# A change to a kernel

A Trainium2 kernel in raw Bass. Each change is traced through the code before it is run; then its result is given, and at the end why.

## The inputs

From the reference program:

~~~python
kernel_name = 'mk_gnn_preln_d2_gnn_r8_c03c21'
~~~

The reference program's inputs, by name, type and shape:

~~~text
x: float32 [50000, 16]
src: int32 [850000]
dst: int32 [850000]
edge_attr_3: float32 [850000, 3]
edge_attr_48: float32 [850000, 48]
edge_type_6: int32 [850000]
L0_gnn_W: float32 [5, 8, 8]
L0_gnn_Bv: float32 [5, 8]
L1_gnn_fc0_w1: float32 [48, 48]
L1_gnn_fc0_b1: float32 [48]
L1_gnn_fc0_w2: float32 [48, 320]
L1_gnn_fc0_b2: float32 [320]
L1_gnn_fc1_w1: float32 [48, 48]
L1_gnn_fc1_b1: float32 [48]
L1_gnn_fc1_w2: float32 [48, 320]
L1_gnn_fc1_b2: float32 [320]
L1_gnn_bn0_gs: float32 [16]
L1_gnn_bn0_bs: float32 [16]
L1_gnn_bn0_gv: float32 [4]
L1_gnn_bn1_gs: float32 [16]
L1_gnn_bn1_bs: float32 [16]
~~~

## The kernel

This version passes the check below. Parts that the changes do not touch are left out, as marked.

~~~python
from contextlib import ExitStack
import numpy as np
import concourse.bass as bass
from concourse import mybir
F32 = mybir.dt.float32
I32 = mybir.dt.int32
F16 = mybir.dt.float16
BF16 = mybir.dt.bfloat16
ALU = mybir.AluOpType
ACT = mybir.ActivationFunctionType
AX = mybir.AxisListType.X
RMAX = bass.bass_isa.ReduceOp.max
P = 128
TPG = 8
GPT = 4
EPT = 2 * GPT
EPG = P * TPG
HALF = EPG // 2
REPL = 4
EPS = 1e-5
NS, NV, SH = 16, 4, 3
H = 48
WN = NS * NS + NS * NV
NT = 5
L0 = 8 * NS
SH_AT, DST_AT, GATE_AT, S_AT, ONE_AT, VEC_AT, ATTR_AT, ROW = 1, 4, 5, 9, 25, 26, 26, 74
TURN_AT = 2 * ROW - 128
SUM_W = 1 + NV * SH + NS
LO = 10
MAGIC = 1.5 * 2.0 ** 23
FAR = 2.0 ** 20
# ... lines 32 to 37 stand in the diff
def build(nc, N, NG, x, src_cols, dst_cols, typ_cols, vec_cols, dst_row, attr, attr_rows, turn_no,
          ident, code, spare, columns, fixed, node_mask, copy_mask, w_l0, b_l0, w1, b1, w2a, w2b,
          gs0, bs0, gv0, gs1, bs1, out):
    K = x.shape[1] // NS
# ... lines 42 to 46 left out
    TURNS = NG // GPT
    BODIES = NG // EPT
    PG = NG // PIECES
    W8 = PG * TPG
    XW = K * NS
    NB = K // 4
    HB = LO * LO
    NBI = max(NB, LO)
    NH = 2 * NG
    HCAP = NH + NB + 2
# ... lines 57 to 62 stand in the diff
    z_tab = dram("z_tab", (NP0 * NT, L0))
    z_idx = dram("z_idx", (P, TT), I32)
    side0 = dram("side0", (P, NG * 2 * TPG))
    side = dram("side", (P, NG * SIDE))
    rows_d = dram("rows_d", ((HCAP + 1) * HALF, ROW))
    bin_d = dram("bin_d", (16 * P,), I32)
# ... lines 69 to 75 left out
    with ExitStack() as ctx:
        def sb(name, shape, dt=F32):
            return ctx.enter_context(nc.sbuf_tensor(name, shape, dt))
        def sem(name):
            return ctx.enter_context(nc.semaphore(name))
        xs = sb("xs", [P, XW])
        TW = max(K * TAB, 8192)
        T_all = sb("T", [P, TW])
        T = T_all[:, 0:K * TAB]
# ... lines 85 to 88 left out
        ones = sb("ones", [P, P])
# ... lines 90 to 103 left out
        bin_sb = sb("bin_sb", [1, 16 * P], I32)
# ... lines 105 to 107 left out
        zero = sb("zero", [P, ZW])
        tri = sb("tri", [P, 2 * P], BF16)
# ... lines 110 to 116 stand in the diff
        for n in (NFIX, TPG * HB, HB, HB, 2 * HB, HB, 2 * NB, 16 * HB, max(16, LO),
                  HB + 2, TPG * HB):
# ... lines 119 to 121 left out
        fixed_sb, cnt8, tot, need, incl, begin, run0, older, gbin, zrow, spread = views
        hot = T_all[:, NFIX:NFIX + LO * W8].bitcast(BF16).rearrange("p (h e l) -> p h e l", h=2, l=LO)
        at, views = 0, []
        for n in (2 * P, NBI, 4 * P, 16, TPG * LO):
# ... lines 126 to 131 stand in the diff
        older = older.rearrange("p (j b) -> p j b", j=16)
        gbin_f, gbin = gbin[:, 0:LO], gbin[:, 0:16].bitcast(I32)
        zrow = zrow.bitcast(I32)
        def carve(sizes):
            views, at = [], 0
            for n in sizes:
                views.append(arena[:, at:at + n])
                at += n
            assert at <= ARENA, at
            return views
        duo = ctx.enter_context(nc.psum_tensor("duo", [P, 2, 512], F32))
        banks = [duo[:, 0, :], duo[:, 1, :]]
        pair = ctx.enter_context(nc.psum_tensor("pair", [P, 2, 512], F32))
        banks += [pair[:, 0, :], pair[:, 1, :]]
        wide = [ctx.enter_context(nc.psum_tensor(f"wide{i}", [P, 2, 512], F32)) for i in range(2)]
# ... lines 147 to 162 left out
        def link(ins):
            chain[0] += 1
            ins.then_inc(c, 1)
            nc.vector.wait_ge(c, chain[0])
# ... lines 167 to 192 left out
        laid_out, bin_out, rows_zeroed = sem("laid_out"), sem("bin_out"), sem("rows_zeroed")
# ... lines 194 to 201 left out
        through = [W8, W8, W8, 3 * W8, 5 * W8, 2 * W8, W8, PG, EPG, EPG // 2, 2 * W8, 8]
# ... lines 203 to 206 left out
            def __init__(b, views):
                b.src, b.dst, b.typ, b.vec, b.side, b.side0, b.zi, b.turn, b.drow, b.rel16, b.hl, b.stat = views
                b.src, b.dst, b.typ, b.zi = (t.bitcast(I32) for t in (b.src, b.dst, b.typ, b.zi))
                b.drow, b.rel16 = b.drow.bitcast(I32), b.rel16.bitcast(BF16)
                b.hl = b.hl.rearrange("p (h e) -> p h e", h=2)
                b.first, b.wide = b.stat[:, 4:5].bitcast(I32), b.stat[:, 5:6].bitcast(I32)
# ... lines 213 to 222 left out
        ui0 = v[6].bitcast(I32).rearrange("p (s t) -> p s t", s=GPT)
        tmp0 = v[7]
# ... lines 225 to 233 stand in the diff
        hT = v[4].rearrange("p (s e) -> p s e", s=2)
# ... lines 235 to 249 stand in the diff
        bxg = v[1].rearrange("p (s t c) -> p s t c", s=GPT, t=TPG)
# ... lines 251 to 255 left out
        bhot = v[6].bitcast(BF16).rearrange("p (s t n) -> p s t n", s=2, t=TPG)
# ... lines 257 to 270 stand in the diff
        node_sq = v[3].bitcast(BF16).rearrange("p (t n) -> p t n", t=TPG - min(SUM_DVE))
# ... lines 272 to 276 left out
        class EdgeLoop:
            def __init__(r, name, n):
# ... lines 279 to 334 left out
        class SumLoop:
            def __init__(r):
                r.ld = [sem(f"sum_ld{s}") for s in range(GPT)]
                r.hot = sem("sum_hot")
                r.squared = sem("sum_squared")
                r.hot_too = sem("sum_hot_too")
                r.vec = sem("sum_vec")
                r.rest = sem("sum_rest")
                r.parted = sem("sum_parted")
# ... lines 344 to 350 stand in the diff
            sp.dma_start(xs[:, :], x).then_inc(x_in, 16)
# ... lines 352 to 427 left out
            def feed():
                R = RA
                def turn(it, u):
                    g = it * EPT + u * GPT
                    own = slice(u * GPT, (u + 1) * GPT)
                    sp.wait_ge(R.inputs_free, g + GPT)
                    sp.wait_ge(R.side_free, g + GPT)
                    sp.dma_start(ea[:, own, :], attr[bass.ds(it * 2 + u, 1), :, :].rearrange("a p (s e) -> p (a s) e", s=GPT)
                                 ).then_inc(R.ld_rest[u], 16)
                    sp.dma_start(drow16[:, own, :], rel16[bass.ds(g * EPG, GPT * EPG)].partition_broadcast(P)
                                 ).then_inc(R.ld_rest[u], 16)
                    sp.dma_start(sd[:, own, :], side[:, bass.ds(g * SIDE, GPT * SIDE)]).then_inc(R.ld_rest[u], 16)
                    sp.dma_start(dst_in[:, own, :], dst_cols[:, bass.ds(g * TPG, GPT * TPG)]).then_inc(R.ld_rest[u], 16)
                    sp.dma_start(attr_in[:, own, :, :], attr_rows[bass.ds(it * 2 + u, 1), :, :].rearrange(
                        "a p (s t c) -> p (a s) t c", s=GPT, t=TPG)).then_inc(R.ld_rest[u], 16)
# ... lines 443 to 463 stand in the diff
                        g = it * GPT + s
                        if not first:
                            sp.wait_ge(R.vec_terms, g - (GPT - 1))
# ... lines 467 to 490 stand in the diff
            feed()
# ... lines 492 to 502 left out
        def _(pool):
# ... lines 504 to 599 left out
            def edges():
# ... lines 601 to 615 left out
                def body(it, last):
                    for s in range(EPT):
                        g = it * EPT + s
                        if s % GPT == 0:
                            wide = pool.value_load(wide_turn[0:1, bass.ds(it * 2 + (s // GPT + 1), 1)], min_val=0, max_val=1)
                        if not (last and s + 3 >= EPT):
                            hand_over(g + 3, (s + 3) % EPT, wide)
                        put_rows(R, g, s)
                wide = pool.value_load(wide_turn[0:1, 0:1], min_val=0, max_val=1)
# ... lines 625 to 629 left out
                body(BODIES - 1, True)
                for s in range(GPT):
# ... lines 632 to 640 stand in the diff
                                       ALU.mult).then_inc(R.vec, 1)
                def rest(g, s):
                    pool.wait_ge(R.vec, g + 1)
                    pool.tensor_tensor(srow[:, s, 1, :, S_AT:S_AT + SW], srow[:, s, 0, :, S_AT:S_AT + SW], supper[:, s, 0], ALU.subtract
                                       ).then_inc(R.rest, 1)
                def last(g, s):
                    pool.wait_ge(R.rest, g + 1)
                    pool.tensor_tensor(srow[:, s, 2, :, S_AT:S_AT + SW], srow[:, s, 1, :, S_AT:S_AT + SW], supper[:, s, 1], ALU.subtract
# ... lines 649 to 655 stand in the diff
                            pool.wait_ge(R.added, 2 * g + h)
                        own = node_sum[:, bass.ds(at * (4 * SW), 4 * SW)]
                        pool.tensor_tensor(own, own, node_new[:, s % 2, h, :], ALU.add).then_inc(R.added, 1)
                def body(it, first):
                    for s in range(GPT):
                        g = it * GPT + s
                        vectors(g, s, it)
                        if not (first and s < 3):
                            add(g - 3, (s - 3) % GPT, first)
                        rest(g, s)
                        last(g, s)
# ... lines 667 to 671 left out
                end = last_turn * GPT + (GPT - 1)
                for i in range(3):
                    add(end - 2 + i, (GPT - 3 + i), False)
            def back():
                R = RB
                turns = pool.value_load(sum_turns[0:1, 0:1], min_val=TURNS - 2, max_val=STURNS - 2) + 2
# ... lines 678 to 684 stand in the diff
                        for t in range(TPG):
                            gather(bxg[:, s, t, 0:TAB], s_tab, brow[:, s, t, DST_AT:DST_AT + 1].bitcast(I32), R.gathered[s])
# ... lines 687 to 701 left out
        def _(pe):
# ... lines 703 to 772 left out
            def edges():
# ... lines 774 to 802 left out
                def weights(g, s, k, first=False):
# ... lines 804 to 806 left out
                    for j in range(2):
                        half = slice(64 * j, 64 * j + 64)
# ... lines 809 to 815 stand in the diff
                        weights(g, s, 0, f)
                        weights(g, s, 1, f)
# ... lines 818 to 823 stand in the diff
                        weights(g, s, 3)
                pe.wait_ge(stage_set_up, 1)
                pick(0, 0)
# ... lines 827 to 838 stand in the diff
                        pe.wait_ge(R.hot, g + 1)
                        pe.wait_ge(R.hot_too, g + 1)
                        pe.wait_ge(R.parted, g + 1)
                        if not first:
                            pe.wait_ge(R.joined, g - (GPT - 1))
                        for h in range(2):
                            for m in range(4):
                                for t in range(4):
                                    last = pe.matmul(sides[s][:, h, m * 3 * SW:(m + 1) * 3 * SW], node_hot[:, s, 4 * h + t, m * P:(m + 1) * P],
                                                     supper[:, s, :, 4 * h + t, :],
                                                     start=t == 0, stop=t == 3)
                        last.then_inc(R.summed, 1)
# ... lines 851 to 854 left out
            def back():
# ... lines 856 to 862 stand in the diff
                        last = pe.matmul(banks[1][:, k * P:(k + 1) * P], both, ident_sb[:, :], start=True, stop=True)
# ... lines 864 to 890 left out
                def body(it, first, last):
                    for s in range(GPT):
                        g = it * GPT + s
                        f = first and s == 0
                        weights(g, s, 0, f)
                        weights(g, s, 1, f)
                        if not (last and s == GPT - 1):
                            hidden(g + 1, (s + 1) % GPT)
                        if not (last and s + 2 >= GPT):
                            turn_attr(g + 2, (s + 2) % GPT, it + (s + 2) // GPT)
                        weights(g, s, 2)
                        weights(g, s, 3)
                        if not f:
                            nodes(g - 1, (s - 1) % GPT, first and s < 3)
# ... lines 905 to 925 left out
        def _(act):
# ... lines 927 to 956 left out
# ... lines 957 to 965 stand in the diff
            def clear_bin(b):
                clear_rows(act.value_load(zrow[0:1, bass.ds(b, 1)], min_val=0, max_val=DUMP * HALF))
# ... lines 968 to 1002 left out
            def edges():
# ... lines 1004 to 1021 left out
                def put_row(g, s, it):
                    act.wait_ge(R.ld_rest[s // GPT], R.rest * it + R.rest)
                    wait_past(act, R.scattered[s % GPT], 16 * TPG * (it * 2 + s // GPT))
                    own = M[:, s % GPT, :, :]
# ... lines 1026 to 1028 left out
                    act.copy(own[:, :, ATTR_AT:ROW], attr_in[:, s, :, :]).then_inc(R.row_put, 1)
                def copy_rows(g, s):
                    act.wait_ge(R.picked, g + 1)
# ... lines 1032 to 1038 stand in the diff
                        ahead, turn = (s + 1) % EPT, it + (s + 1) // EPT
                        more = not (last and s == EPT - 1)
                        put_row(g, s, it)
                        if more:
                            squares(g + 1, ahead, turn, 0)
                            relu(g + 1, ahead, f)
                            squares(g + 1, ahead, turn, 4)
                        if not (last and s + 2 >= EPT):
# ... lines 1047 to 1052 stand in the diff
                act.sem_inc(R.side_free, EPT)
# ... lines 1054 to 1056 left out
                hot_bins(0, 0, True)
# ... lines 1058 to 1071 stand in the diff
                        last = act.activation(node_sq[:, t - n, :], ids512[:, :], ACT.Square, scale=-1.0, bias=srow[:, s, 0, t, 0:1])
                    last.then_inc(R.squared, 1)
                    act.wait_ge(R.squared, g + 1)
# ... lines 1075 to 1078 left out
                def body(it, first):
                    for s in range(GPT):
                        hot_nodes(it * GPT + s, s, it, first)
# ... lines 1082 to 1085 left out
            def back():
                R = RB
                last_turn = act.value_load(sum_turns[0:1, 0:1], min_val=TURNS - 2, max_val=STURNS - 2) + 1
                def copy_attr(g, s, first=False):
# ... lines 1090 to 1092 left out
                    act.copy(bea[:, s % 2, :], banks[1][:, :]).then_inc(R.ea_copied, 1)
                def relu(g, s, first=False):
                    act.wait_ge(R.hid, g + 1)
                    if not first:
# ... lines 1097 to 1103 stand in the diff
                    last.then_inc(R.squared, 1)
                def hot_nodes(g, s, first):
                    act.wait_ge(R.squared, g + 1)
# ... lines 1107 to 1109 left out
                def body(it, first, last):
                    for s in range(GPT):
                        g = it * GPT + s
                        if not (last and s == GPT - 1):
                            relu(g + 1, (s + 1) % GPT, first and s == 0)
                        squares(g, s, it)
                        if not (last and s + 2 >= GPT):
                            copy_attr(g + 2, (s + 2) % GPT)
                        hot_nodes(g, s, first and s < 2)
# ... lines 1119 to 1132 left out
        def _(dve):
# ... lines 1134 to 1274 left out
            after = incl[:, here]
# ... lines 1276 to 1278 left out
            link(ts(tot, after, -float(DUMP + 1), None, ALU.add))
            link(tt(tot, tot, need, ALU.mult))
# ... lines 1281 to 1293 stand in the diff
                    g = it * GPT + s
                    dve.wait_ge(R.ld_rest[s], R.rest * it + R.rest)
# ... lines 1296 to 1346 left out
            def edges():
# ... lines 1348 to 1368 left out
                def own_run(g, s):
# ... lines 1370 to 1374 left out
                    tt(own_slot.rearrange("p (h t b) -> p h t b", h=2, b=NB),
                       pair[:, :, 0:OHW // 2].rearrange("p h (t b) -> p h t b", b=NB),
                       run0.unsqueeze(2).broadcast_to([P, 2, TPG // 2, NB]), ALU.add).then_inc(R.far, 1)
                    dve.wait_ge(R.far, g + 1)
                    tt(run0[:, 0], run0[:, 0], pair[:, 1, OHW // 2:OHW // 2 + NB], ALU.add).then_inc(R.ran, 1)
                def slot(g, s, it):
# ... lines 1381 to 1405 stand in the diff
                dve.sem_inc(R.inputs_free, EPT)
# ... lines 1407 to 1423 stand in the diff
                        last = ts(node_hot[:, s, t, :], ids512[:, :], srow[:, s, 0, t, 0:1], None, ALU.is_equal)
                    last.then_inc(R.hot, 1)
                def join(g, s, first):
                    dve.wait_ge(R.summed, g + 1)
# ... lines 1428 to 1432 left out
                def body(it, first):
                    for s in range(GPT):
                        hot_nodes(it * GPT + s, s, it, first)
                        if not (first and s < 2):
                            join(it * GPT + (s - 2), (s - 2) % GPT, first)
# ... lines 1438 to 1443 left out
            def back(into):
# ... lines 1445 to 1465 left out
                def reduce_(g, s, k, first):
                    dve.wait_ge(R.prod, 4 * g + k + 1)
                    if k == 0 and not first:
                        dve.wait_ge(R.summed, g - 1)
# ... lines 1470 to 1476 stand in the diff
                        last = ts(bhot[:, s % 2, t, :], ids512[:, :], brow[:, s, t, 0:1], None, ALU.is_equal)
                    last.then_inc(R.hot_dve, 1)
                def rest0(g, s, first):
                    dve.wait_ge(R.red, 4 * g + 4)
                    if not first:
                        dve.wait_ge(R.summed, g - 1)
                    tt(bmsg[:, s % 2, :, 1, :], bmsg[:, s % 2, :, 0, :], bupper[:, s % 2, :, 0, :], ALU.subtract).then_inc(R.rest, 1)
                def rest1(g, s):
# ... lines 1485 to 1491 stand in the diff
                        dve.wait_ge(R.added, 2 * g)
                    red(bnew.rearrange("p h (m c) -> p h m c", m=4),
# ... lines 1494 to 1605 left out
def lay_out(i):
    f = np.float32
    a = {k: np.asarray(v) for k, v in i.items()}
    N, E = a["x"].shape[0], a["src"].shape[0]
    K = -(-N // (P * 8)) * 8
    NP = P * K
    step = EPG * PIECES
    EP = -(-E // step) * step
    NG = EP // EPG
# ... lines 1615 to 1621 left out
    vec = fill(a["edge_attr_3"], 0)
# ... lines 1623 to 1634 left out
        both = np.zeros((P, P), f)
        for j, at in enumerate(rows):
# ... lines 1637 to 1673 left out
    arrays, N, NG, K = lay_out(inputs)
# ... lines 1675 to 1678 left out
    build(nc, N, NG, out=out, **aps)
    r = run_bass_kernel_spmd(nc, [{"in_" + k: v for k, v in arrays.items()}], core_ids=[0])
    return r.results[0]["out_x"].reshape(P * K, NS)[:N]
~~~

## The check

Each version is built for the chip and then run in the instruction-level simulator with its race detector on. The run must end, and the outputs must be finite and agree with the reference within bounds. A version can fail by a data race, a semaphore race, a deadlock, NaN or inf, wrong values, a read of memory that it has not written, or a refusal by the build. The simulator fills memory that was never written with NaN and refuses most reads of bytes that still belong to an earlier tile. The race detector takes semaphore waits and drains, with what follows from them, as order. Queue order serves between TensorE's matmuls and transposes, except in the row-tile case below; on another engine it does not order a compute instruction's write after an earlier compute instruction's read, whatever the distance. It also counts as data races, when nothing orders them, two engines on one PSUM bank and 32-partition quadrant, reads included; two matmuls from different row tiles of one tiling mode into one bank and quadrant; and two Pool instructions in which different Q7 cores both read or both write the same 16 partitions, the cores being counted from each operand's start partition. A wait on an engine's compute instruction covers its earlier compute instructions. Most reads of SBUF or PSUM bytes last written under another tensor's name are refused, padding included.

## Change 1, to the kernel above

~~~diff
--- before.py
+++ after.py
@@ -32,6 +32,8 @@
 SUM_DVE = (6, 5)
 BACK_DVE = 4
 SIDE = 5 * TPG
+EARLY = 512
+HROW = 96
 TAB = NV * SH + NS
 PIECES = 16
 ZW = 1280
@@ -57,6 +59,9 @@
     DUMP = HCAP
     STURNS = (NH + NB + 2 * GPT - 1) // (2 * GPT)
     OHW = TPG * NB
+    EBODY = BODIES - EARLY // EPT
+    ETURNS = EARLY // (2 * GPT)
+    assert EARLY % (2 * EPT) == 0 and 2 * EPT * (EBODY - 1) - NB >= EARLY and EARLY <= 32 * 16
     assert K % 4 == 0 and NB <= HB and 5 * NB <= 512 and HCAP <= 16 * P and (HCAP + 1) * HALF <= FAR
     def dram(name, shape, dt=F32):
         return nc.dram_tensor(name, shape, dt, kind="Internal").ap()
@@ -110,7 +115,7 @@
         bins98 = sb("bins98", [P, NBI])
         ids512 = sb("ids512", [P, 4 * P], F16)
         sum_turns = sb("sum_turns", [P, 2], I32)
-        ARENA = max(26816, K * TAB, 4 * XW)
+        ARENA = max(NB * 4 * SUM_W + 15680, K * TAB, 4 * XW)
         arena = sb("arena", [P, ARENA])
         NFIX = 2 * P + NBI + 4 * P + 16 + TPG * LO
         at, views = 0, []
@@ -126,6 +131,9 @@
             views.append(fixed_sb[:, at:at + n])
             at += n
         tri_f, bins_f, ids_f, gno, tmask = views
+        half_hot = [older[:, 0:4 * 4 * P // 2], zero[:, 0:4 * 4 * P // 2]]
+        half_hot = [v_.bitcast(BF16).rearrange("p (t n) -> p t n", t=4) for v_ in half_hot]
+        half_at = sum((NFIX, TPG * HB, HB, HB, 2 * HB, HB, 2 * NB, 16 * HB, max(16, LO), HB + 2, TPG * HB))
         cnt8 = cnt8.rearrange("p (t b) -> p t b", t=TPG)
         incl = incl.rearrange("p (u b) -> p u b", u=2)
         run0 = run0.rearrange("p (h b) -> p h b", h=2)
@@ -225,9 +233,16 @@
         first_i, first0 = v[8].bitcast(I32), v[9]
         columns_sb = v[10]
         rel0 = v[11]
-        v = carve([EPT * EPG // 2, EPT * EPG // 2, GPT * TPG * 32, 2 * 2 * WN, EPG, EPG, GPT * TPG * ROW, GPT * OHW // 2,
+        SW = SUM_W
+        v = carve([NB * 4 * SW, EPT * EPG // 2, GPT * TPG * 32, 2 * 2 * WN, EPG, EPG, GPT * TPG * ROW,
                    OHW // 2, OHW, TPG, EPT * SIDE, GPT * TPG, EPT * TPG, EPT * TPG * H, EPT * 3 * NS // 2])
-        drow16 = v[0].bitcast(BF16).rearrange("p (s e) -> p s e", s=EPT)
+        node_sum = v[0]
+        at = half_at
+        for n in (EPT * EPG // 2, GPT * OHW // 2, 4 * SW):
+            v.append(T_all[:, at:at + n])
+            at += n
+        assert at <= TW, at
+        drow16 = v[15].bitcast(BF16).rearrange("p (s e) -> p s e", s=EPT)
         ea = v[1].rearrange("p (s e) -> p s e", s=EPT)
         xg = v[2].rearrange("p (s t c) -> p s t c", s=GPT, t=TPG)
         prod = v[3].rearrange("p (s t w) -> p s t w", s=2, t=2)
@@ -235,15 +250,20 @@
         G = v[5].bitcast(BF16).rearrange("p (s e) -> p s e", s=2)
         Mflat = v[6]
         M = Mflat.rearrange("p (s t c) -> p s t c", s=GPT, t=TPG)
-        bin_hot = v[7].bitcast(BF16).rearrange("p (s w) -> p s w", s=GPT)
-        bin_sq = v[8].bitcast(BF16)
-        own_slot = v[9]
-        di = v[10].bitcast(I32)
-        sd = v[11].rearrange("p (s t) -> p s t", s=EPT)
-        ui = v[12].bitcast(I32).rearrange("p (s t) -> p s t", s=GPT)
-        dst_in = v[13].bitcast(I32).rearrange("p (s t) -> p s t", s=EPT)
-        attr_in = v[14].rearrange("p (s t c) -> p s t c", s=EPT, t=TPG)
-        window = v[15].bitcast(BF16).rearrange("p (s c) -> p s c", s=EPT)
+        bin_hot = v[16].bitcast(BF16).rearrange("p (s w) -> p s w", s=GPT)
+        bin_sq = v[7].bitcast(BF16)
+        own_slot = v[8]
+        di = v[9].bitcast(I32)
+        sd = v[10].rearrange("p (s t) -> p s t", s=EPT)
+        ui = v[11].bitcast(I32).rearrange("p (s t) -> p s t", s=GPT)
+        dst_in = v[12].bitcast(I32).rearrange("p (s t) -> p s t", s=EPT)
+        attr_in = v[13].rearrange("p (s t c) -> p s t c", s=EPT, t=TPG)
+        window = v[14].bitcast(BF16).rearrange("p (s c) -> p s c", s=EPT)
+        half_new = v[17]
+        half_rows = T_all[:, 0:4 * 4 * HROW]
+        half_upper = half_rows.bitcast(BF16).rearrange("p (s t c w) -> p s t c w", s=4, t=4, w=2)[:, :, :, :, 1]
+        half_rows = half_rows.rearrange("p (s t c) -> p s t c", s=4, t=4)
+        assert 4 * 4 * HROW <= NFIX + TPG * HB and S_AT + 3 * SW <= HROW
         v = carve([GPT * TPG * ROW, GPT * TPG * 32, 2 * 2 * WN, EPG, 2 * EPG // 2, 2 * TPG * 3 * NS,
                    2 * TPG * 4 * P // 2, (TPG - BACK_DVE) * 4 * P // 2, TPG * NV * SH, 8 * NS])
         brow = v[0].rearrange("p (s t c) -> p s t c", s=GPT, t=TPG)
@@ -257,14 +277,12 @@
         bsq = v[7].bitcast(BF16).rearrange("p (t n) -> p t n", t=TPG - BACK_DVE)
         vtmp = v[8].rearrange("p (t j c) -> p t j c", j=NV, c=SH)
         bnew = v[9].rearrange("p (h w) -> p h w", h=2)
-        SW = SUM_W
         v = carve([NB * 4 * SW, GPT * 3 * TPG * ROW])
         at = 0
         for n in (GPT * TPG * 4 * P // 2, (TPG - min(SUM_DVE)) * 4 * P // 2, 2 * 8 * SW):
             v.append(T_all[:, at:at + n])
             at += n
         assert at <= TW, at
-        node_sum = v[0]
         srow = v[1].rearrange("p (s q t c) -> p s q t c", s=GPT, q=3, t=TPG)
         supper = v[1].bitcast(BF16).rearrange("p (s q t c w) -> p s q t c w", s=GPT, q=3, t=TPG, w=2)[:, :, :, :, S_AT:S_AT + SW, 1]
         node_hot = v[2].bitcast(BF16).rearrange("p (s t n) -> p s t n", s=GPT, t=TPG)
@@ -344,7 +362,18 @@
                 r.summed = sem("sum_summed")
                 r.joined = sem("sum_joined")
                 r.added = sem("sum_added")
-        R_SUM = SumLoop()
+        class HalfLoop:
+            def __init__(r):
+                r.ld = [sem(f"half_ld{s}") for s in range(4)]
+                r.vec = sem("half_vec")
+                r.rest = sem("half_rest")
+                r.parted = sem("half_parted")
+                r.squared = sem("half_squared")
+                r.hot = sem("half_hot")
+                r.summed = sem("half_summed")
+                r.joined = sem("half_joined")
+                r.added = sem("half_added")
+        R_SUM, R_HALF = SumLoop(), HalfLoop()
         R0, RA, RB = EdgeLoop("l0", 0), EdgeLoop("a", 1), BackLoop()
         @block.sync
         def _(sp):
@@ -443,21 +472,45 @@
                     for s in range(GPT):
                         first = sp.value_load(first_sb[0:1, bass.ds(g + s, 1)], min_val=0, max_val=NP - P)
                         sp.dma_start(window[:, u * GPT + s, :], h_parts[bass.ds(first, P), :]).then_inc(R.ld_rest[u], 16)
+                def half(i, u):
+                    if not isinstance(i, int) or i >= 4:
+                        sp.wait_ge(R_HALF.summed, i - 3)
+                    sp.dma_start(half_rows[:, u, :, 0:ROW], rows_d[bass.ds(listed_row(i), HALF), :].rearrange("(p t) c -> p t c", t=4)
+                                 ).then_inc(R_HALF.ld[u], 16)
+                def halves(it, u):
+                    for j in range(GPT):
+                        i = (it - EBODY) * EPT + (u * GPT - 2 + j)
+                        if not isinstance(i, int) or i >= 0:
+                            half(i, (u * GPT - 2 + j) % 4)
                 for u in range(2):
                     turn(0, u)
-                with sp.Fori(1, BODIES) as it:
+                with sp.Fori(1, EBODY) as it:
                     for u in range(2):
                         turn(it, u)
-            own_pair = sp.alloc_register("own_pair")
-            def half_groups():
-                return sp.value_load(sum_turns[0:1, 1:2], min_val=1, max_val=NH + NB)
-            def first_row(g, end):
-                sp.reg_mov(own_pair, 2 * g)
-                sp.reg_alu(own_pair, own_pair, end, ALU.min)
-                return sp.snap(own_pair, min_val=0, max_val=NH + NB) * HALF
+                sp.wait_ge(laid_out, 2)
+                sp.dma_start(bin_d.rearrange("(p j) -> p j", j=16), gbin).then_inc(bin_out, 16)
+                sp.wait_ge(bin_out, 16)
+                sp.dma_start(bin_sb[:, :], bin_d.unsqueeze(0)).then_inc(bin_out, 16)
+                for u in range(2):
+                    turn(EBODY, u)
+                    if u == 0:
+                        sp.wait_ge(bin_out, 32)
+                        for s in range(GPT):
+                            sp.wait_ge(R.scattered[s], 16 * TPG * 2 * (EBODY - 1))
+                    halves(EBODY, u)
+                with sp.Fori(EBODY + 1, BODIES) as it:
+                    for u in range(2):
+                        turn(it, u)
+                        halves(it, u)
+                for i in range(EARLY - 2, EARLY):
+                    half(i, i % 4)
+            own_half = sp.alloc_register("own_half")
+            def listed_row(i):
+                sp.reg_mov(own_half, sp.value_load(bin_sb[0:1, bass.ds(i, 1)], min_val=0, max_val=P * HCAP))
+                sp.reg_alu(own_half, own_half, 7, ALU.logical_shift_right)
+                return sp.snap(own_half, min_val=0, max_val=NH + NB) * HALF
             def feed_back():
                 R = RB
-                end = half_groups()
                 turns = sp.value_load(sum_turns[0:1, 0:1], min_val=TURNS - 2, max_val=STURNS - 2) + 2
                 def turn(it, first=False):
                     for s in range(GPT):
@@ -467,24 +520,23 @@
                             sp.wait_ge(R.hot, g - (GPT - 1))
                             sp.wait_ge(R.hot_dve, g - (GPT - 1))
                             sp.wait_ge(R.turned, g - (GPT - 1))
-                        sp.dma_start(brow[:, s].rearrange("p (h t) c -> p h (t c)", h=2),
-                                     rows_d[bass.ds(first_row(g, end), EPG), :].rearrange(
-                                         "(h p t) c -> p h (t c)", h=2, t=4)).then_inc(R.ld[s], 16)
+                        for h in range(2):
+                            sp.dma_start(brow[:, s, 4 * h:4 * h + 4, :], rows_d[bass.ds(listed_row(2 * g + h), HALF), :].rearrange(
+                                "(p t) c -> p t c", t=4)).then_inc(R.ld[s], 16)
                 turn(0, True)
                 with sp.Fori(1, turns) as it:
                     turn(it)
             def feed_sum():
                 R = R_SUM
-                end = half_groups()
-                turns = sp.value_load(sum_turns[0:1, 0:1], min_val=TURNS - 2, max_val=STURNS - 2) + 2
+                turns = sp.value_load(sum_turns[0:1, 1:2], min_val=TURNS - 2 - ETURNS, max_val=STURNS - 2 - ETURNS) + 2
                 def turn(it, first=False):
                     for s in range(GPT):
                         g = it * GPT + s
                         if not first:
                             sp.wait_ge(R.summed, g - (GPT - 1))
-                        sp.dma_start(srow[:, s, 0].rearrange("p (h t) c -> p h (t c)", h=2),
-                                     rows_d[bass.ds(first_row(g, end), EPG), :].rearrange(
-                                         "(h p t) c -> p h (t c)", h=2, t=4)).then_inc(R.ld[s], 16)
+                        for h in range(2):
+                            sp.dma_start(srow[:, s, 0, 4 * h:4 * h + 4, :], rows_d[bass.ds(listed_row(2 * g + h + EARLY), HALF), :].rearrange(
+                                "(p t) c -> p t c", t=4)).then_inc(R.ld[s], 16)
                 turn(0, True)
                 with sp.Fori(1, turns) as it:
                     turn(it)
@@ -632,9 +684,10 @@
                     pool.wait_ge(R.scattered[s], 16 * TPG * TURNS)
             def sums():
                 R = R_SUM
-                last_turn = pool.value_load(sum_turns[0:1, 0:1], min_val=TURNS - 2, max_val=STURNS - 2) + 1
+                last_turn = pool.value_load(sum_turns[0:1, 1:2], min_val=TURNS - 2 - ETURNS, max_val=STURNS - 2 - ETURNS) + 1
+                own_bin = pool.alloc_register("own_bin")
                 def vectors(g, s, it):
-                    pool.wait_ge(R.ld[s], 16 * it + 16)
+                    pool.wait_ge(R.ld[s], 32 * it + 32)
                     pool.tensor_tensor(srow[:, s, 0, :, VEC_AT:VEC_AT + NV * SH].rearrange("p t (j c) -> p t j c", c=SH),
                                        srow[:, s, 0, :, GATE_AT:GATE_AT + NV].unsqueeze(3).broadcast_to([P, TPG, NV, SH]),
                                        srow[:, s, 0, :, SH_AT:SH_AT + SH].unsqueeze(2).broadcast_to([P, TPG, NV, SH]),
@@ -649,7 +702,9 @@
                                        ).then_inc(R.parted, 1)
                 def add(g, s, first):
                     for h in range(2):
-                        at = pool.value_load(bin_sb[0:1, bass.ds(2 * g + h, 1)], min_val=0, max_val=NB - 1)
+                        pool.reg_mov(own_bin, pool.value_load(bin_sb[0:1, bass.ds(2 * g + h + EARLY, 1)], min_val=0, max_val=P * HCAP))
+                        pool.reg_alu(own_bin, own_bin, P - 1, ALU.bitwise_and)
+                        at = pool.snap(own_bin, min_val=0, max_val=NB - 1)
                         if h == 0:
                             pool.wait_ge(R.joined, g + 1)
                         if h or not first:
@@ -678,7 +733,7 @@
                 def body(it, first):
                     for s in range(GPT):
                         g = it * GPT + s
-                        pool.wait_ge(R.ld[s], 16 * it + 16)
+                        pool.wait_ge(R.ld[s], 32 * it + 32)
                         if not first:
                             pool.wait_ge(R.prod, 4 * g - 4 * (GPT - 1))
                         pool.sem_inc(paced, 1)
@@ -809,7 +864,18 @@
                         last = pe.matmul(wide[k % 2][:, j, 0:WN], hT[half, s % 2, k * P:(k + 1) * P],
                                          w2_sb[0][half, :], start=True, stop=True)
                     last.then_inc(R.weights, 1)
-                def body(it, first, last):
+                def half_sums(i, u):
+                    pe.wait_ge(R_HALF.hot, i + 1)
+                    pe.wait_ge(R_HALF.parted, i + 1)
+                    if not isinstance(i, int) or i >= 2:
+                        pe.wait_ge(R_HALF.joined, i - 1)
+                    for m in range(4):
+                        at = WN + (m % 2) * 3 * SW
+                        for t in range(4):
+                            last = pe.matmul(wide[u % 2][:, m // 2, at:at + 3 * SW], half_hot[u % 2][:, t, m * P:(m + 1) * P],
+                                             half_upper[:, u % 4, t, S_AT:S_AT + 3 * SW], start=t == 0, stop=t == 3)
+                    last.then_inc(R_HALF.summed, 1)
+                def body(it, first, last, early=False):
                     for s in range(EPT):
                         g = it * EPT + s
                         f = first and s == 0
@@ -818,6 +884,9 @@
                         if not (last and s == EPT - 1):
                             hidden(g + 1, (s + 1) % EPT, it + (s + 1) // EPT)
                         rank(g, s)
+                        i = (it - EBODY) * EPT + (s - 1)
+                        if early and (not isinstance(i, int) or i >= 0):
+                            half_sums(i, (s - 1) % EPT)
                         weights(g, s, 2)
                         if not (last and s + 2 >= EPT):
                             pick(g + 2, (s + 2) % EPT)
@@ -827,12 +896,16 @@
                 hidden(0, 0, 0)
                 pick(1, 1)
                 body(0, True, False)
-                with pe.Fori(1, BODIES - 1) as it:
+                with pe.Fori(1, EBODY) as it:
                     body(it, False, False)
-                body(BODIES - 1, False, True)
+                body(EBODY, False, False, True)
+                with pe.Fori(EBODY + 1, BODIES - 1) as it:
+                    body(it, False, False, True)
+                body(BODIES - 1, False, True, True)
+                half_sums(EARLY - 1, EPT - 1)
             def sums():
                 R = R_SUM
-                turns = pe.value_load(sum_turns[0:1, 0:1], min_val=TURNS - 2, max_val=STURNS - 2) + 2
+                turns = pe.value_load(sum_turns[0:1, 1:2], min_val=TURNS - 2 - ETURNS, max_val=STURNS - 2 - ETURNS) + 2
                 def body(it, first):
                     for s in range(GPT):
                         g = it * GPT + s
@@ -856,7 +929,7 @@
                 R = RB
                 last_turn = pe.value_load(sum_turns[0:1, 0:1], min_val=TURNS - 2, max_val=STURNS - 2) + 1
                 def turn_attr(g, s, it):
-                    pe.wait_ge(R.ld[s], 16 * it + 16)
+                    pe.wait_ge(R.ld[s], 32 * it + 32)
                     wait_past(pe, R.ea_copied, g)
                     for k in range(4):
                         both = brow[:, s, 2 * k:2 * k + 2, :].rearrange("p t c -> p (t c)")[:, TURN_AT:2 * ROW]
@@ -957,9 +1030,6 @@
             last_turn = act.value_load(last_turn_sb[0:1, 0:1], min_val=2, max_val=TURNS - 1)
             R = R0
             act.wait_ge(laid_out, 1)
-            act.dma_start(bin_d.rearrange("(p j) -> p j", j=16), gbin).then_inc(bin_out, 16)
-            act.wait_ge(bin_out, 16)
-            act.dma_start(bin_sb[:, :], bin_d.unsqueeze(0)).then_inc(bin_out, 16)
             def clear_rows(at):
                 act.dma_start(rows_d[bass.ds(at, HALF), :].rearrange("(p t) c -> p (t c)", t=4), zero[:, 0:4 * ROW]
                               ).then_inc(rows_zeroed, 16)
@@ -1032,7 +1102,16 @@
                     act.wait_ge(R.x_free, g + 1)
                     act.copy(xg[:, s % GPT, :, 12:12 + NS],
                              banks[1][:, 0:TPG * NS].rearrange("p (t c) -> p t c", c=NS)).then_inc(R.x_copied, 1)
-                def body(it, first, last):
+                def half_nodes(i, u, k):
+                    act.wait_ge(R_HALF.ld[u % 4], 16 * k + 16)
+                    if not isinstance(i, int) or i >= 2:
+                        act.wait_ge(R_HALF.summed, i - 1)
+                    for t in range(4):
+                        last = act.activation(half_hot[u % 2][:, t, :], ids512[:, :], ACT.Square, scale=-1.0, bias=half_rows[:, u % 4, t, 0:1])
+                    last.then_inc(R_HALF.squared, 1)
+                    act.wait_ge(R_HALF.squared, i + 1)
+                    act.activation(half_hot[u % 2], half_hot[u % 2], ACT.Relu, scale=-1.0, bias=ones[:, 0:1]).then_inc(R_HALF.hot, 1)
+                def body(it, first, last, early=False):
                     for s in range(EPT):
                         g = it * EPT + s
                         f = first and s == 0
@@ -1047,6 +1126,8 @@
                             copy_rows(g + 2, (s + 2) % EPT)
                         if more:
                             hot_bins(g + 1, ahead, first and s < 3)
+                        if early:
+                            half_nodes((it - EBODY) * EPT + s, s, (it - EBODY) * 2 + s // 4)
                         act.wait_ge(R.row_put, g + 1)
                         act.sem_inc(R.side_free, 1)
                 act.wait_ge(stage_set_up, 1)
@@ -1058,14 +1139,18 @@
                 relu(0, 0, True)
                 copy_rows(1, 1)
                 body(0, True, False)
-                with act.Fori(1, BODIES - 1) as it:
+                with act.Fori(1, EBODY) as it:
                     body(it, False, False)
-                body(BODIES - 1, False, True)
+                act.wait_ge(rows_zeroed, 16 * (NB + 2))
+                body(EBODY, False, False, True)
+                with act.Fori(EBODY + 1, BODIES - 1) as it:
+                    body(it, False, False, True)
+                body(BODIES - 1, False, True, True)
             def sums():
                 R = R_SUM
-                last_turn = act.value_load(sum_turns[0:1, 0:1], min_val=TURNS - 2, max_val=STURNS - 2) + 1
+                last_turn = act.value_load(sum_turns[0:1, 1:2], min_val=TURNS - 2 - ETURNS, max_val=STURNS - 2 - ETURNS) + 1
                 def hot_nodes(g, s, it, first):
-                    act.wait_ge(R.ld[s], 16 * it + 16)
+                    act.wait_ge(R.ld[s], 32 * it + 32)
                     wait_past(act, R.hot_too, g)
                     n = SUM_DVE[s % 2]
                     for t in range(n, TPG):
@@ -1097,7 +1182,7 @@
                         act.wait_ge(R.weights, 4 * g - 4)
                     act.activation(bhT[:, s % 2, :], banks[0][:, :], ACT.Relu, bias=b1_sb[1][:, :]).then_inc(R.relu, 1)
                 def squares(g, s, it):
-                    act.wait_ge(R.ld[s], 16 * it + 16)
+                    act.wait_ge(R.ld[s], 32 * it + 32)
                     wait_past(act, R.hot, g)
                     for t in range(BACK_DVE, TPG):
                         last = act.activation(bsq[:, t - BACK_DVE, :], ids512[:, :], ACT.Square, scale=-1.0, bias=brow[:, s, t, 0:1])
@@ -1281,13 +1366,52 @@
             link(ts(zrow[:, 0:HB], tot, float(DUMP), float(HALF), ALU.add, ALU.mult))
             for h in range(2):
                 link(ts(zrow[:, HB + h:HB + h + 1], after[:, HB - 1:HB], float(h), float(HALF), ALU.add, ALU.mult))
-            link(dve.tensor_copy(sum_turns[:, 1:2], after[:, HB - 1:HB]))
             link(ts(tot[:, 0:1], after[:, HB - 1:HB], 0.5 / GPT, -1.0 - 0.5 / GPT - (0.5 - 0.25 / GPT), ALU.mult, ALU.add))
             link(ts(sum_turns[:, 0:1], tot[:, 0:1], MAGIC, -MAGIC, ALU.add, ALU.add))
-            link(tt(older, begin.unsqueeze(1).broadcast_to([P, 16, HB]), gno.unsqueeze(2).broadcast_to([P, 16, HB]), ALU.is_le))
-            link(red(tot[:, 0:16], older, AX, ALU.add))
-            link(ts(gbin, tot[:, 0:16], -1.0, float(NB - 1), ALU.add, ALU.min))
+            link(ts(sum_turns[:, 1:2], sum_turns[:, 0:1], -float(ETURNS), None, ALU.add))
             dve.sem_inc(laid_out, 1)
+            def list_halves():
+                full, run, run_, least, shown, offset, step_at, more = (spread[:, k * HB:(k + 1) * HB] for k in range(8))
+                total = after[:, HB - 1:HB]
+                link(dve.memset(full, 0.0))
+                link(stt(full[:, 0:NB], begin[:, 0:NB], -float(HALF), run0[:, 0], ALU.mult, ALU.add))
+                link(ts(full[:, 0:NB], full[:, 0:NB], 1.0 / HALF, FAR / HALF - (0.5 - 0.5 / HALF), ALU.mult, ALU.add))
+                link(ts(full[:, 0:NB], full[:, 0:NB], MAGIC, -MAGIC, ALU.add, ALU.add))
+                link(dve.tensor_copy(run, full))
+                a, b, step = run, run_, 1
+                while step < HB:
+                    link(dve.tensor_copy(b[:, 0:step], a[:, 0:step]))
+                    link(tt(b[:, step:HB], a[:, step:HB], a[:, 0:HB - step], ALU.add))
+                    a, b, step = b, a, 2 * step
+                link(tt(full, a, full, ALU.subtract))
+                link(ts(full, full, float(EARLY), None, ALU.min))
+                link(ts(least, a, float(EARLY), None, ALU.min))
+                link(tt(offset, begin, full, ALU.subtract))
+                link(tt(a[:, 0:NB], offset[:, 1:NB + 1], offset[:, 0:NB], ALU.subtract))
+                link(tt(b[:, 0:NB], least[:, 1:NB + 1], least[:, 0:NB], ALU.subtract))
+                link(ts(more[:, 0:1], gno[:, 0:1], float(EARLY), None, ALU.is_lt))
+                link(ts(more[:, 1:2], more[:, 0:1], -1.0, 1.0, ALU.mult, ALU.add))
+                link(tt(a[:, 0:NB], a[:, 0:NB], b[:, 0:NB], ALU.subtract))
+                link(stt(step_at[:, 0:NB], a[:, 0:NB], more[:, 0:1], b[:, 0:NB], ALU.mult, ALU.add))
+                link(tt(shown, after, least, ALU.subtract))
+                link(ts(shown, shown, float(EARLY), None, ALU.add))
+                link(tt(a, least, shown, ALU.subtract))
+                link(stt(shown, a, more[:, 0:1], shown, ALU.mult, ALU.add))
+                link(ts(more[:, 2:3], least[:, 0:1], -float(EARLY), None, ALU.add))
+                link(tt(more[:, 2:3], more[:, 2:3], more[:, 1:2], ALU.mult))
+                past = older[:, :, 0:NB]
+                link(tt(past, shown[:, 0:NB].unsqueeze(1).broadcast_to([P, 16, NB]), gno.unsqueeze(2).broadcast_to([P, 16, NB]), ALU.is_le))
+                link(red(tot[:, 0:16], past, AX, ALU.add))
+                link(ts(tot[:, 0:16], tot[:, 0:16], float(NB - 1), None, ALU.min))
+                link(tt(past, past, step_at[:, 0:NB].unsqueeze(1).broadcast_to([P, 16, NB]), ALU.mult))
+                link(red(tot[:, 16:32], past, AX, ALU.add))
+                link(tt(tot[:, 16:32], tot[:, 16:32], gno, ALU.add))
+                link(tt(tot[:, 16:32], tot[:, 16:32], more[:, 2:3].broadcast_to([P, 16]), ALU.add))
+                link(tt(tot[:, 16:32], tot[:, 16:32], total.broadcast_to([P, 16]), ALU.min))
+                link(ts(tot[:, 16:32], tot[:, 16:32], float(P), None, ALU.mult))
+                link(tt(tot[:, 0:16], tot[:, 0:16], tot[:, 16:32], ALU.add))
+                link(dve.tensor_copy(gbin, tot[:, 0:16]))
+                dve.sem_inc(laid_out, 1)
             turns = dve.value_load(last_turn_sb[0:1, 0:1], min_val=2, max_val=TURNS - 1) + 1
             def layer0_wide(it):
                 for s in range(GPT):
@@ -1381,25 +1505,62 @@
                     wait_past(dve, R.scattered[s % GPT], 16 * TPG * (it * 2 + s // GPT))
                     with nc.allow_low_precision(reason="row numbers are whole numbers under 2 ** 24"):
                         red(ui[:, s % GPT, :], own_slot.rearrange("p (t b) -> p t b", b=NB), AX, ALU.max).then_inc(R.idx_ready, 1)
-                def body(it, first, last):
+                def half_vectors(i, u, k):
+                    dve.wait_ge(R_HALF.ld[u % 4], 16 * k + 16)
+                    own = half_rows[:, u % 4]
+                    tt(own[:, :, VEC_AT:VEC_AT + NV * SH].rearrange("p t (j c) -> p t j c", c=SH),
+                       own[:, :, GATE_AT:GATE_AT + NV].unsqueeze(3).broadcast_to([P, 4, NV, SH]),
+                       own[:, :, SH_AT:SH_AT + SH].unsqueeze(2).broadcast_to([P, 4, NV, SH]), ALU.mult).then_inc(R_HALF.vec, 1)
+                def half_rest(i, u, q, signal, done):
+                    dve.wait_ge(done, i + 1)
+                    at = S_AT + q * SW
+                    own = half_rows[:, u % 4]
+                    tt(own[:, :, at + SW:at + 2 * SW], own[:, :, at:at + SW], half_upper[:, u % 4, :, at:at + SW], ALU.subtract
+                       ).then_inc(signal, 1)
+                def half_join(i, u):
+                    dve.wait_ge(R_HALF.summed, i + 1)
+                    if not isinstance(i, int) or i >= 1:
+                        dve.wait_ge(R_HALF.added, i)
+                    red(half_new.rearrange("p (j m c) -> p j m c", j=2, m=2),
+                        wide[u % 2][:, :, WN:WN + 6 * SW].rearrange("p j (m q c) -> p j m c q", m=2, q=3), AX, ALU.add
+                        ).then_inc(R_HALF.joined, 1)
+                def half_add(i, at):
+                    dve.wait_ge(R_HALF.joined, i + 1)
+                    own = node_sum[:, bass.ds(at * (4 * SW), 4 * SW)]
+                    tt(own, own, half_new, ALU.add).then_inc(R_HALF.added, 1)
+                def body(it, first, last, early=False):
                     for s in range(EPT):
                         g = it * EPT + s
                         f = first and s == 0
+                        i, u, k = (it - EBODY) * EPT + s, s, (it - EBODY) * 2 + s // 4
+                        late = early and (not isinstance(i, int) or i >= 2)
                         if not (last and s + 2 >= EPT):
                             build_G(g + 2, (s + 2) % EPT, it + (s + 2) // EPT)
                         multiply(g, s, 0, f)
+                        if early:
+                            half_vectors(i, u, k)
                         multiply(g, s, 1, f)
                         reduce_(g, s, 0, it)
+                        if early:
+                            half_rest(i, u, 0, R_HALF.rest, R_HALF.vec)
                         multiply(g, s, 2, f)
                         reduce_(g, s, 1, it)
+                        if early:
+                            half_rest(i, u, 1, R_HALF.parted, R_HALF.rest)
                         own_run(g, s)
+                        if late:
+                            at = half_bin(i - 2)
+                            half_join(i - 2, u)
                         multiply(g, s, 3, f)
                         reduce_(g, s, 2, it)
                         slot(g, s, it)
+                        if late:
+                            half_add(i - 2, at)
                         reduce_(g, s, 3, it)
                         dve.wait_ge(R.red, 4 * g + 4)
                         dve.sem_inc(R.x_free, 1)
                         dve.sem_inc(R.inputs_free, 1)
+                link(dve.memset(node_sum, 0.0))
                 link(dve.memset(Mflat, 1.0))
                 dve.sem_inc(stage_set_up, 1)
                 dve.sem_inc(R.x_free, GPT)
@@ -1407,17 +1568,31 @@
                 build_G(0, 0, 0)
                 build_G(1, 1, 0)
                 body(0, True, False)
-                with dve.Fori(1, BODIES - 1) as it:
+                with dve.Fori(1, EBODY - 1) as it:
                     body(it, False, False)
-                body(BODIES - 1, False, True)
+                list_halves()
+                body(EBODY - 1, False, False)
+                dve.wait_ge(bin_out, 32)
+                body(EBODY, False, False, True)
+                with dve.Fori(EBODY + 1, BODIES - 1) as it:
+                    body(it, False, False, True)
+                body(BODIES - 1, False, True, True)
+                for i in range(EARLY - 2, EARLY):
+                    at = half_bin(i)
+                    half_join(i, i)
+                    half_add(i, at)
+                dve.wait_ge(R_HALF.added, EARLY)
+            own_bins = [dve.alloc_register(f"own_bin{h}") for h in range(2)]
+            def half_bin(i, h=0):
+                dve.reg_mov(own_bins[h], dve.value_load(bin_sb[0:1, bass.ds(i, 1)], min_val=0, max_val=P * HCAP))
+                dve.reg_alu(own_bins[h], own_bins[h], P - 1, ALU.bitwise_and)
+                return dve.snap(own_bins[h], min_val=0, max_val=NB - 1)
             def sums():
                 R = R_SUM
-                last_turn = dve.value_load(sum_turns[0:1, 0:1], min_val=TURNS - 2, max_val=STURNS - 2) + 1
-                dve.wait_ge(bin_out, 32)
-                link(dve.memset(node_sum, 0.0))
+                last_turn = dve.value_load(sum_turns[0:1, 1:2], min_val=TURNS - 2 - ETURNS, max_val=STURNS - 2 - ETURNS) + 1
                 dve.sem_inc(stage_set_up, 1)
                 def hot_nodes(g, s, turn, first):
-                    dve.wait_ge(R.ld[s], 16 * turn + 16)
+                    dve.wait_ge(R.ld[s], 32 * turn + 32)
                     if not first:
                         dve.wait_ge(R.summed, g - (GPT - 1))
                     for t in range(SUM_DVE[s % 2]):
@@ -1470,7 +1645,7 @@
                     red(bmsg[:, s % 2, 2 * k:2 * k + 2, 0, :], bprod[:, k % 2].rearrange("p t (j i) -> p t j i", i=I),
                         AX, ALU.add).then_inc(R.red, 1)
                 def hot_nodes(g, s, it, first):
-                    dve.wait_ge(R.ld[s], 16 * it + 16)
+                    dve.wait_ge(R.ld[s], 32 * it + 32)
                     if not first:
                         dve.wait_ge(R.summed, g - 1)
                     for t in range(BACK_DVE):
@@ -1485,7 +1660,7 @@
                     dve.wait_ge(R.rest, g + 1)
                     tt(bmsg[:, s % 2, :, 2, :], bmsg[:, s % 2, :, 1, :], bupper[:, s % 2, :, 1, :], ALU.subtract).then_inc(R.parted, 1)
                 def bins_of(g):
-                    return [dve.value_load(bin_sb[0:1, bass.ds(2 * g + h, 1)], min_val=0, max_val=NB - 1) for h in range(2)]
+                    return [half_bin(2 * g + h, h) for h in range(2)]
                 def join(g, s, first):
                     dve.wait_ge(R.summed, g + 1)
                     if not first:
~~~

### Trace

1. Hunks in order.
- Constants `EARLY = 512`, `HROW = 96`; `EBODY`, `ETURNS = 64`; one new assert.
- `ARENA` resized.
- `half_hot`: two bf16 views, of `older` (T) and of `zero`; `half_at`.
- Stage-A carve: `node_sum` first in `arena`; `drow16`, `bin_hot`, `half_new` move to T at `half_at`; `half_rows` at T[0:1536].
- New semaphores `R_HALF`.
- SP: `half`, `halves`, the `bin_d`/`bin_sb` DMAs behind `laid_out >= 2`; `listed_row`; two DMAs per `R.ld[s]`.
- Pool: `ld` waits 32; bin taken as `& 127`.
- PE: `half_sums` into `wide[u % 2]` columns from `WN`.
- ACT: bin DMAs removed; `half_nodes`; wait on `rows_zeroed`.
- DVE: `list_halves`, `half_vectors`, `half_rest`, `half_join`, `half_add`, `memset(node_sum)` moved, `half_bin`.

2. Shapes. `SW = 1 + 12 + 16 = 29`; `WN = 320`. `S_AT + 3*SW = 96 <= HROW`. The `half_sums` outputs span columns 320..407 and 407..494, inside 512. `older[:, 0:1024]` fits 1600; `zero[:, 0:1024]` fits 1280. Arena after `node_sum`: 4096 + 1024 + 1280 + 1024 + 1024 + 2368 + 8 + 320 + 32 + 64 + 3072 + 192 = 14504, plus 12·NB. The assert `NB <= HB` allows 100; at NB = 98 the sum is 15680 exactly. T needs `half_at` + 4096 + 16·NB + 116, against `TW` = 28·K = 112·NB. `half_at` is about 4980, so at NB = 98 the end is about 10760 against 10976. Both fit.

3. Counts of i. `BODIES - EBODY = 64` bodies of 8 give i = 0..511. SP at `EBODY`, u=0 loads i = 0, 1 (−2, −1 skipped); u=1 loads 2..5; the last body reaches 63·8 + 5 = 509; the tail loads 510, 511. The slot is i % 4 throughout. `k = 2(it−EBODY) + s//4 = i//4`, so `16k + 16` counts that slot's DMAs. PE runs i = s−1 up to 510, then `half_sums(511, 7)`, parity i % 2. DVE joins i−2 with u = s, the same parity. All totals reach 512.

4. Slot reuse of `half_rows`. Is load i ordered after the readers of i−4? `sp.wait_ge(R_HALF.summed, i - 3)` means sums i−4 are done, and those waited `hot` and `parted` at i−3, which cover the ACT and DVE reads and writes. Columns 38..96 are written by `half_rest` before PE reads them: q=0 writes 38..67, q=1 writes 67..96. Closed.

5. `half_hot` reuse. Squares for i wait `summed >= i-1`, so PE's read for i−2 is complete. The first write to `zero` comes after `act.wait_ge(rows_zeroed, 16 * (NB + 2))`. The first write to `older` (i=0) waits `ld[0]`, issued by SP after `laid_out >= 2`, which follows the linked reads of `past`. Closed for the printed readers; other readers of `zero` are left out.

6. `half_new` and `node_sum`. Join i waits `added >= i`; add i waits `joined >= i+1`, and the join's wait orders add i after add i−1. The memset is linked. Closed.

7. `rows_d` reads during scatter. SP waits `scattered[s] >= 16*TPG*2*(EBODY-1)`: bodies 0..EBODY−2 have landed. `list_halves` runs after DVE's body EBODY−2 and reads `run0` as it stands then, so only halves filled by those bodies are listed in the first `EARLY` entries, which `half` reads. The assert gives at least 512 full halves. The arithmetic rests on left-out definitions of `begin` and `after`; no fault shows.

8. PSUM `wide`. `half_sums` writes `wide[u % 2][:, m // 2, ...]`, so both banks of that tensor over all partitions. `weights(g, s, k)` writes `wide[k % 2][:, j, 0:WN]`, the same banks. The Trainium skill, "PSUM — Partial Sum Buffer", states that two engines on one bank and quadrant collide even at disjoint columns, reads included. Lines 804 to 806 (waits of `weights`) and the body of `multiply` are left out; `multiply` by its name and the `R.weights` signal is the DVE reader of `wide[k % 2]`.

9. PE write against `multiply`. PE order in group g, with G = g − 8·EBODY: `weights 0`, `weights 1`, `hidden`, `rank`, `half_sums(G−1)`, `weights 2`, `pick`, `weights 3`. `half_sums(i)` waits `hot >= i+1`, `parted >= i+1`, `joined >= i−1`.
- `parted` for i = G−1 is DVE's `half_rest` in group g−1, before `multiply(g−1, 3)`.
- `joined >= i−1` is join(i−2), run in DVE's group with index i = G−1, again g−1, before `multiply(g−1, 3)`.
- `hot` is ACT's `half_nodes(G−1)` in its group g−1.
None of these names a DVE instruction of group g.

10. First trip: body `EBODY`, s=1, i=0, u=0. PE writes `wide[0]` right after `weights(g,1,0)` has filled `wide[0]` and incremented `R.weights`. DVE's `multiply(g,1,0)` reads `wide[0]` once `R.weights` arrives. Is that read ordered before `half_sums(0)`? The waits of step 9 stop at group g−1. `hidden(g+1)` and `rank(g)` sit between, with waits left out, but the printed DVE order offers nothing after `multiply(g,0)` that they could need: `build_G(g+2)` comes before it, and `own_run(g)` consumes `rank(g)`. Is it ordered after? `multiply` is unchanged and knows nothing of `R_HALF.summed`; DVE's first wait on sums(0) is `half_join(0)` in group s=2. The pair is unordered: PE write and DVE read on one bank and quadrant. For s=2, i=1, the same holds for `wide[1]` and `multiply(g,2,1)`.

11. Row tiles. `weights(g,s,0)` writes bank j from operand partitions `64*j..64*j+64`; `half_sums` uses all 128 partitions. These are different tiling modes, so the row-tile clause does not apply. Each `start=True` clears bits of a bank in which every earlier group has finished accumulating in PE program order, so values hold.

12. `half_join` against PE. join(i−2) sits between `multiply(g,2)` and `multiply(g,3)` and reads `wide[s % 2]`. For odd s it reads `wide[1]`, which `weights(g,s,3)` writes. That write needs only `multiply(g,1)` to have freed the tensor, and PE's next wait on `joined` for this join is in `half_sums` of group g+1. For even s, `weights(g+1,0)` writes `wide[0]` ahead of that same wait. This is a second unordered bank pair, met from i=2 on.

13. Deadlock check. SP's half(i) waits `summed >= i−3`; sums(i−4) run in PE group i−3. At u=1, loads 2..5 need sums(1), in group s=2, whose inputs came with turn u=0. At the next u=0, loads 6..9 need sums(5), in group 6, fed by the prior turn. `turn(EBODY, 0)` waits on the first half of DVE's body EBODY−1, which needs nothing later from SP; `bin_out >= 32` was issued earlier. No cycle.

14. Semaphores. `R.ld[s]` now takes two DMAs per trip and every printed wait reads `32*it + 32`, the full count. `laid_out` reaches 1, then 2, from one engine. `bin_out` 16 is waited before the second DMA. The Pool's `bin_sb` read in `sums` follows the stage change, whose lines are left out.

15. Weighing. Space, counts and SBUF reuse close on printed lines. The bank sharing in `wide` does not: steps 10 and 12 show PE and DVE on one bank and quadrant with no printed wait in either direction, on every schedule, first at body `EBODY`, s=1. A builder refusal over registers or int conversion is not shown by the printed lines. The forecast is a data race, a PSUM bank conflict on `wide[0]`.

Verdict before the run: it fails with a data race (chance of passing: 7 in 100).

### Result

The version failed with a data race.

~~~text
PsumBankConflict: PSUM bank conflict (core 0): PE WRITE(wide0) and the earlier DVE READ(wide0) both use PSUM bank 4, partitions 0-31, and nothing orders them: the earlier instruction is DVE instruction #5939 and engine PE is only synchronized with DVE instructions through #5934.
Prior Instruction I-16106 : DVE TensorTensor wait:S[a_red]>=1283 out=[dt.float32@arena_set+16488:[[27048, 128], [1, 640]]] in=[dt.float32@wide0_set:[[1024, 128], [512, 2], [1, 320]], dt.float32@arena_set+15732:[[27048, 128], [128, 2], [0, 20], [1, 16]]] op=AluOpType.mult  update:S[a_prod]++1
Current Instruction I-8331 :  PE Matmult wait:S[half_parted]>=1 out=[dt.float32@wide0_set+320:[[1024, 128], [1, 87]]] in=[dt.bfloat16@T_set+19:[[21952, 128], [2, 87]], dt.bfloat16@T_set+4916:[[21952, 128], [1, 128]]] start_tensor_calc=True stop_tensor_calc=False tile_size=(128, 128) tile_position=(0, 0) 
~~~

## Trying a fix

Step 10 found it: `half_sums(0)`, waiting `half_parted>=1`, writes `wide0` bank 4 while DVE #5939, `multiply(g, s, 0)` with `a_red>=1283`, may read it; PE knows DVE through #5934. PE must wait on `R.prod`, also at the tail, and on `joined` for step 12's pair.

~~~diff
--- before.py
+++ after.py
@@ -887,8 +887,11 @@
                         i = (it - EBODY) * EPT + (s - 1)
                         if early and (not isinstance(i, int) or i >= 0):
+                            pe.wait_ge(R.prod, 4 * g + (2 - s % 2))
                             half_sums(i, (s - 1) % EPT)
                         weights(g, s, 2)
                         if not (last and s + 2 >= EPT):
                             pick(g + 2, (s + 2) % EPT)
+                        if early and (not isinstance(i, int) or i >= 1):
+                            pe.wait_ge(R_HALF.joined, i)
                         weights(g, s, 3)
                 pe.wait_ge(stage_set_up, 1)
@@ -903,4 +906,5 @@
                     body(it, False, False, True)
                 body(BODIES - 1, False, True, True)
+                pe.wait_ge(R.prod, 4 * EPT * BODIES)
                 half_sums(EARLY - 1, EPT - 1)
             def sums():
~~~

Odd s waits for `multiply(g, s, 0)`, even s for `multiply(g, s, 1)`, the tail for the last product. Before `weights(g, s, 3)`, `joined >= i` covers the join of index i - 1, which DVE runs before `multiply(g, s, 3)`, so neither this write nor the next `wide[0]` write meets that read. No cycle shows. The risks are left-out waits, the likely count of `R.prod`, and a hidden fault in `list_halves` or at the stage change; a pass is more likely than not. Chance of passing: 77 in 100.

The patched version passed the check.

The run confirms the three waits together; no run tested one alone, nor the patched version on a chip. They cure both bank pairs and keep the early sums in `wide`. Given up: `weights(g, s, 3)` can no longer overlap the join for even s, where only the next group's `weights(g, s, 0)` needs that order. The message shows one instruction that reads `wide0` adding 1 to `a_prod`; that `multiply` adds four per group, and what `weights` waits for, rest on left-out lines.

## Why change 1 failed

The deciding rule comes from the Trainium skill, "PSUM — Partial Sum Buffer": two engines on one bank and quadrant at once collide, even at disjoint columns. Before the change only `weights` wrote `wide` in the printed lines of this loop, and its left-out waits likely guarded the DVE read.

By the same page a chip raises `PSUM_COLLISION` (status 1004), and the reader can get wrong data when the accesses overlap; not run on a chip.

The trace in hindsight. Step 10 decided it, and steps 8 and 9 supplied the rule and the waits; these hold.

Step 10 guessed at the left-out waits of `hidden` and `rank`, and step 8 at the body of `multiply`; the message agrees with both. Step 2's assumed NB = 98 holds: 98 × 116 + 15680 = 27048, and 112 × 98 × 2 = 21952. The doubt about a build refusal is settled, since the kernel built.

Step 12's second pair rests on the left-out waits of `weights` and was not reached by the failing run. The patched version orders it with a wait on `R_HALF.joined`, so its pass does not show whether the check would have reported that pair. Step 11's "values hold" agrees with the pass, since the sums stay in the same columns of `wide`.

To carry over. When a change places a new matmul output in spare columns of a PSUM bank already in use, list every access to that bank and quadrant. Find what orders each access by another engine against the new write, and each access by an engine other than the new reader's, the old matmul writes included, against the new read.
